# A change to a kernel

A Trainium2 kernel in raw Bass. Each change is traced through the code before it is run; then its result is given, and at the end why.

## The inputs

From the reference program:

~~~python
kernel_name = 'mk_decoder_postln_d2_seqx_r4_e1c7a7'
~~~

The reference program's inputs, by name, type and shape:

~~~text
x: float32 [8, 256, 256]
ctx_1024: float32 [8, 120, 256]
mask_BxSxS2_ik0: int32 [8, 256, 120]
L0_attn_W_Q: float32 [16, 64, 256]
L0_attn_W_K: float32 [16, 64, 256]
L0_attn_W_V: float32 [16, 64, 256]
L0_attn_W_O: float32 [16, 256, 64]
L0_xattn_W: float32 [256, 256]
L0_xattn_b: float32 [256]
L0_ffn_gate_w: float32 [256, 8]
L0_ffn_dense_1_w: float32 [8, 1024, 256]
L0_ffn_dense_1_b: float32 [8, 1024]
L0_ffn_dense_2_w: float32 [8, 256, 512]
L0_ffn_dense_2_b: float32 [8, 256]
L1_attn_Wq: float32 [256, 256]
L1_attn_Wk: float32 [256, 256]
L1_attn_Wv: float32 [256, 256]
L1_attn_gate_w: float32 [256, 256]
L1_attn_gate_b: float32 [256]
L1_attn_p_w: float32 [256, 256]
L1_attn_p_b: float32 [256]
L1_attn_out_w: float32 [256, 256]
L1_attn_out_b: float32 [256]
L1_attn_clock_w: float32 [256, 16]
L1_attn_clock_b: float32 [16]
L1_attn_ln1_g: float32 [256]
L1_attn_ln1_b: float32 [256]
L1_attn_ln2_g: float32 [256]
L1_attn_ln2_b: float32 [256]
L1_attn_mlp_w1: float32 [256, 1024]
L1_attn_mlp_b1: float32 [1024]
L1_attn_mlp_w2: float32 [1024, 256]
L1_attn_mlp_b2: float32 [256]
L1_xattn_Wq: float32 [256, 256]
L1_xattn_Wk: float32 [256, 256]
L1_xattn_Wv: float32 [256, 256]
L1_xattn_Wp: float32 [256, 256]
L1_xattn_bp: float32 [256]
L1_ffn_W_r: float32 [256, 256]
L1_ffn_W_k: float32 [256, 256]
L1_ffn_W_v: float32 [256, 256]
L1_ffn_mu_r: float32 [256]
L1_ffn_mu_k: float32 [256]
~~~

## The kernel

This version passes the check below. Parts that the changes do not touch are left out, as marked.

~~~python
import concourse.bass as bass
from concourse import mybir
from contextlib import ExitStack
import numpy as np
F32 = mybir.dt.float32
I32 = mybir.dt.int32
U32 = mybir.dt.uint32
ALU = mybir.AluOpType
ACT = mybir.ActivationFunctionType
AX = mybir.AxisListType
B, S, D = 8, 256, 256
S2 = 120
P = 128
# ... lines 14 to 16 left out
GT = GB * S
NT = GT // P
# ... lines 19 to 21 left out
E0 = H0 * DH0
# ... lines 23 to 26 left out
EARLY = 3
SLOT_TILES = 2 * B * S // P + NE - 1
SLOTS = SLOT_TILES * P
# ... lines 30 to 38 left out
        self.psum = ctx.enter_context(nc.psum_tensor("bank", [P, 8 * 512], F32))
        self.bank = [self.psum[:, i * 512:(i + 1) * 512] for i in range(8)]
# ... lines 41 to 44 left out
    def sem(self, name):
        s = self.free.pop() if self.free else self.ctx.enter_context(self.nc.semaphore(name))
        self.used.append(s)
        return s
# ... lines 49 to 108 left out
def load_expert(sp, dram, keep, e):
    w1, w2, b1, b2 = keep["experts"]
    done = keep["expload"][e % EARLY]
    sp.dma_start(w1[:, e * W1:(e + 1) * W1].rearrange("p (k n) -> p k n", k=KD),
                 dram["w1"].rearrange("e (k p) n -> e p k n", p=P)[e]).then_inc(done, 16)
    sp.dma_start(w2[:, e * W2:(e + 1) * W2].rearrange("p (k n) -> p k n", k=FC),
                 dram["w2"].rearrange("e (k p) n -> e p k n", p=P)[e]).then_inc(done, 16)
    sp.dma_start(b2[:, e * D:(e + 1) * D], dram["b2"][e:e + 1, :].to_broadcast([P, D])).then_inc(done, 16)
def attention_layers(nc, dram, memory, keep):
    with ExitStack() as ctx:
        sb = memory.take
        bank = memory.bank
        sem = memory.sem
        w1, w2, b1, b2 = keep["experts"]
        ident = keep["ident"]
        wq, wk, wv = (sb([P, KD, E0]) for _ in range(3))
# ... lines 125 to 130 left out
        xg, xt = sb([P, NT, D]), sb([P, KD, GT])
        qt, kt = sb([P, PAIRS0, GT]), sb([P, PAIRS0, GT])
        v = sb([P, NT, E0])
# ... lines 134 to 136 left out
        memory.mark = max(memory.mark, keep["behind"])
        OH = 2 * NT
        turning = sb([P, 2 * OH * P])
        probt = cut(turning, 0, (2, 2, CAUSAL))
        latehots = cut(turning, 0, (OH, 2, P))
        firsthots = sb([P, OH // 2, 2, P])
        weighthots = wv[:, :, :].rearrange("p k (h r n) -> p (k h) r n", r=2, n=P)
        tokenhots = xt[:, :, :].rearrange("p k (h r n) -> p (k h) r n", r=2, n=P)
        zt = sb([P, PAIRS0, GT])
        x1, x1t = sb([P, NT, D]), sb([P, KD, GT])
        mem, memt = sb([S2, GB, D]), sb([P, KD, GB, S2])
        maski, maskf = sb([P, NT, S2], I32), sb([P, NT, S2])
        qx = sb([P, KD, GT])
        probx, probxt = sb([P, NT, S2]), sb([S2, NT, P])
        mxx, negx, sumx, invx = (sb([P, NT]) for _ in range(4))
        x2t = sb([P, KD, GT])
        score8, top8 = sb([P, NT, NE]), sb([P, NT, 8])
        at8 = sb([P, NT, 8], U32)
        gd, ge, gq = (sb([P, NT]) for _ in range(3))
        lane, earlier, ones = sb([P, P]), sb([P, P]), sb([P, P])
        token, expert, number = sb([P, TILES]), sb([P, NT, NE]), sb([P, SLOT_TILES])
        both, running = sb([P, NT, NE]), sb([P, TILES + 1, NE])
        picked, high = sb([P, 2, NT, NE]), sb([P, 2, NT])
        code, low = sb([P, 2, TILES]), sb([P, 2, TILES])
        length, end, spare = sb([P, NE]), sb([P, NE]), sb([P, NE])
        passed = sb([P, SLOT_TILES, NE - 1])
        owner, column = sb([P, SLOT_TILES]), sb([P, SLOT_TILES])
        index, table = sb([P, 1]), sb([P, P])
        ROUND = 1.5 * 2 ** 23
        REGION = B * S // P
        qweights, kweights, vweights = (sem(f"a_{n}weights") for n in "qkv")
        weights, xloaded, loaded, const, rowsout = (sem(f"a_{n}") for n in ("weights", "xloaded", "loaded", "const", "rowsout"))
        chunk, ev_act, ev_dve = sem("chunk"), sem("ev_act"), sem("ev_dve")
        scores, shifted, exped, probs = sem("scores"), sem("shifted"), sem("exped"), sem("probs")
        tposed, tcopied, heads, zcopied = sem("tposed"), sem("tcopied"), sem("heads"), sem("zcopied")
        xmm, qxr, masked, inverted = sem("xmm"), sem("qxr"), sem("masked"), sem("inverted")
        xlogit, xshift, xexp, xtp, xtc = (sem(n) for n in ("xlogit", "xshift", "xexp", "xtp", "xtc"))
        gmm, gread, gdiff, gexp = sem("gmm"), sem("gread"), sem("gdiff"), sem("gexp")
        tables, chosen, counted, ranked = sem("tables"), sem("chosen"), sem("counted"), sem("ranked")
# ... lines 176 to 181 stand in the diff
        FINAL, HALF0 = G - 1, NT // GB
        HEADS, QUERIED, SUMMED, SCORED = (0, 2), (7, 5), (6, 4), (0, 2)
        TURNED1, TURNED2 = (6, 4), (7, 5)
# ... lines 185 to 190 stand in the diff
        LOADS = 3 + GB
        TURN1, QUERIES, LOGITS, TURNX, SUMS, TURN2, GATE = 3, 5, 7, 10, 12, 15, 17
        CHOOSE, COUNT, RANK = 19, 21, 23
        block = ctx.enter_context(nc.Block())
        def tok(t):
            return slice(t * P, (t + 1) * P)
        def batch(b):
            return slice(b * S, (b + 1) * S)
        def tiles_of(b):
            return range(HALF0 * b, HALF0 * b + HALF0)
        def both_of(n):
            return bank[n][:, :].rearrange("p (k n) -> p k n", k=KD)
        def hot(n):
            quarter = OH // 2
            if n < quarter:
                return firsthots[:, n, :, :]
            if n < 3 * quarter:
                return weighthots[:, n - quarter, :, :]
            if n < 4 * quarter:
                return tokenhots[:, n - 3 * quarter, :, :]
            if n < 6 * quarter:
                return latehots[:, n - 4 * quarter, :, :]
            return (firsthots if n < 7 * quarter else tokenhots)[:, n % quarter, :, :]
        def free_after(n):
            return n - 3 * OH + 1 if n < 3 * OH + OH // 2 else n - 2 * OH + 1
        def x2(g, t):
            return keep["x"][:, NT * g + t, :]
        @block.sync
        def _(sp):
            def load_x(g):
                sp.dma_start(xt[:, :, :], dram["xt"].rearrange("(k p) n -> p k n", p=P)[:, :, bass.ts(g, GT)]).then_inc(xloaded, 16)
            def load_rest(g):
                sp.dma_start(xg[:, :, :], dram["x"].rearrange("(g t p) n -> g p t n", p=P, t=NT)[g]).then_inc(loaded, 16)
                sp.dma_start(maski[:, :, :], dram["mask"].rearrange("(g t p) n -> g p t n", p=P, t=NT)[g]).then_inc(loaded, 16)
# ... lines 225 to 232 stand in the diff
            load_rest(0)
            for g in range(G):
                if g + 1 < G:
                    sp.wait_ge(chunk, NCH * g + NCH)
                    load_x(g + 1)
                else:
                    sp.wait_ge(zcopied, UNITS * G)
                    sp.dma_start(b1[:, :, :], dram["b1"].rearrange("p (e c) -> p e c", e=NE)).then_inc(keep["b1load"], 16)
                    for e in range(EARLY - 1):
                        load_expert(sp, dram, keep, e)
                for t in range(NT):
                    sp.wait_ge(n2.normed, NT * g + t + 1)
                    sp.dma_start(dram["x2"].rearrange("(i p) n -> i p n", p=P)[NT * g + t], x2(g, t)).then_inc(rowsout, 16)
                if g + 1 < G:
                    sp.wait_ge(n1.added, NT * g + NT)
                    sp.wait_ge(masked, g + 1)
                    sp.wait_ge(xlogit, NT * g + NT)
                    sp.wait_ge(n2.product, NT * g + NT)
                    load_rest(g + 1)
            sp.wait_ge(placed, OH + OH // 2)
            load_expert(sp, dram, keep, EARLY - 1)
            sp.wait_ge(rowsout, 16 * NT * G)
        @block.gpsimd
        def _(pool):
            pool.memset(ident[:, :], 0.0)
            pool.memset(mask0[:, :], 0.0)
            pool.memset(minus_half[:, :], -0.5)
            pool.memset(eps[:, :], EPS)
            pool.drain()
            pool.affine_select(out=ident[:, :], in_=ident[:, :], compare_op=ALU.not_equal, fill=1.0, base=0,
                               pattern=[[-1, P]], channel_multiplier=1)
            for c in (0, S):
                pool.affine_select(out=mask0[:, c:c + P], in_=mask0[:, c:c + P], compare_op=ALU.is_ge,
                                   fill=-1e10, base=0, pattern=[[-1, P]], channel_multiplier=1)
            pool.drain()
            pool.nop().then_inc(const, 1)
            pool.memset(earlier[:, :], 1.0)
            pool.memset(ones[:, :], 1.0)
# ... lines 271 to 287 left out
            def last_rstd(n, b):
                h = slice(HALF0 * b, HALF0 * b + HALF0)
# ... lines 290 to 293 left out
            for g in range(G):
                for j in range(UNITS):
                    pool.wait_ge(inverted, UNITS * g + j + 1)
                    for t in range(2):
                        c = slice(t * P, t * P + P * (t + 1))
                        part = prob[:, j % SLOTS0, :, c]
                        last = pool.tensor_tensor(part, part, inv[:, j % SLOTS0, :, t:t + 1].to_broadcast([P, 2, P * (t + 1)]), ALU.mult)
                    last.then_inc(probs, 1)
                    if g == FINAL - 1 and j % 4 == 0:
                        pool.wait_ge(ranked, 1)
                        one_hot(j // 4)
                    if g == FINAL and j % 2 == 0:
                        pool.wait_ge(ranked, 2)
                        one_hot(OH // 2 + j // 2)
                if g < FINAL:
                    norm_rstd(pool, g, n1, eps[:, :], minus_half[:, :])
                    norm_rstd(pool, g, n2, eps[:, :], minus_half[:, :])
            one_hot(OH + 4)
            one_hot(OH + 5)
            last_rstd(n1, 0)
            one_hot(OH + 6)
            one_hot(OH + 7)
            pool.wait_ge(ranked, G - 1)
            pool.wait_ge(heads, UNITS * G)
            for n in range(2 * OH, 2 * OH + 6):
                one_hot(n)
            last_rstd(n1, 1)
            one_hot(2 * OH + 6)
            one_hot(2 * OH + 7)
            last_rstd(n2, 0)
            last_rstd(n2, 1)
            pool.wait_ge(ranked, G)
            for n in range(3 * OH, 3 * OH + OH // 2):
                one_hot(n)
            pool.wait_ge(ranked, G + 1)
            for n in range(3 * OH + OH // 2, 4 * OH):
                one_hot(n, both_parts=False)
        @block.tensor
        def _(pe):
            def project(g, c):
                if c == 0:
# ... lines 335 to 340 stand in the diff
                    if c < QK:
                        w, r = (wq if c < PAIRS0 else wk)[:, k, tok(c % PAIRS0)], xt[:, k, :]
                    else:
                        t, h = (c - QK) // 2, (c - QK) % 2
                        w, r = xt[:, k, tok(t)], wv[:, k, h * 512:(h + 1) * 512]
                    last = pe.matmul(bank[c % 2][:, :], w, r, start=k == 0, stop=k == KD - 1)
                last.then_inc(chunk, 1)
            def unit_scores(g, i):
                b, m = i // PAIRS0, i % PAIRS0
                if i >= 2:
                    pe.wait_ge(shifted, UNITS * g + i - 1)
                for t in range(2):
                    for n in range(2):
                        r = slice(DH0 * n, DH0 * n + DH0)
                        last = pe.matmul(bank[SCORES[i % 2][n]][:, t * P:t * P + P * (t + 1)],
                                         kt[r, m, b * S + t * P:b * S + (t + 1) * P],
                                         qt[r, m, b * S:b * S + P * (t + 1)], start=True, stop=True)
                last.then_inc(scores, 1)
            def unit_turn(g, j):
                pe.wait_ge(probs, UNITS * g + j + 1)
                if j >= 1:
                    pe.wait_ge(tcopied, UNITS * g + j)
                for n in range(2):
                    for k, c in enumerate((0, P, S)):
                        last = pe.transpose(bank[2 + n][:, k * P:(k + 1) * P],
                                            prob[:, j % SLOTS0, n, c:c + P], ident[:, :])
                last.then_inc(tposed, 1)
            def unit_heads(g, j):
                b, m = j // PAIRS0, j % PAIRS0
                pe.wait_ge(tcopied, UNITS * g + j + 1)
                if j >= 2:
                    pe.wait_ge(zcopied, UNITS * g + j - 1)
                for k, queries, probs_of in ((0, slice(0, S), slice(0, S)), (1, slice(P, S), slice(S, S + P))):
                    for n in range(2):
                        h = 2 * m + n
                        last = pe.matmul(bank[4 + j % 2][DH0 * n:DH0 * n + DH0, queries], v[:, 2 * b + k, h * DH0:(h + 1) * DH0],
                                         probt[:, j % 2, n, probs_of], start=k == 0, stop=k == 1)
                last.then_inc(heads, 1)
# ... lines 379 to 452 left out
                pe.wait_ge(n1.copied, NT * FINAL + b + 1)
                for c in range(KD):
                    for k in range(KD):
                        last = pe.matmul(both_of(QUERIED[b])[:, c, :], wx[:, k, tok(c)], x1t[:, k, batch(b)], start=k == 0, stop=k == KD - 1)
                last.then_inc(xmm, 1)
            def last_logits(b):
                pe.wait_ge(lastqueries, b + 1)
                pe.wait_ge(lastadded, b + 1)
                for i, t in enumerate(tiles_of(b)):
                    for k in range(KD):
                        last = pe.matmul(bank[HEADS[b]][:, i * S2:(i + 1) * S2], qx[:, k, tok(t)], memt[:, k, b, :],
                                         start=k == 0, stop=k == KD - 1)
                last.then_inc(lastlogits, 1)
            def last_weights(b):
                for i, t in enumerate(tiles_of(b)):
                    pe.wait_ge(xexp, NT * FINAL + t + 1)
                    last = pe.transpose(bank[HEADS[b] + 1][0:S2, tok(i)], probx[:, t, :], ident[:, :])
                last.then_inc(xtp, 1)
            def last_sums(b):
                pe.wait_ge(xtc, NT * FINAL + b + 1)
                for i, t in enumerate(tiles_of(b)):
                    last = pe.matmul(both_of(SUMMED[b])[:, i, :], probxt[:, t, :], mem[:, b, :], start=True, stop=True)
                last.then_inc(lastsums, 1)
            def last_gate(b):
                pe.wait_ge(n2.copied, NT * FINAL + b + 1)
                for i, t in enumerate(tiles_of(b)):
                    for k in range(KD):
                        last = pe.matmul(bank[SCORED[b]][:, i * NE:(i + 1) * NE], x2t[:, k, tok(t)], gate_w[:, k, :],
                                         start=k == 0, stop=k == KD - 1)
                last.then_inc(gmm, 1)
            def last_count(b):
                first = NT * FINAL + HALF0 * b
                counts = bank[SUMMED[b]]
                pe.wait_ge(chosen, FINAL + b + 1)
                pe.matmul(counts[:, 0:HALF0 * NE], earlier[:, :], both[:, HALF0 * b:HALF0 * b + HALF0, :].rearrange("p t e -> p (t e)"),
                          start=True, stop=False)
                last = pe.matmul(counts[:, 0:HALF0 * NE], ones[:, :], running[:, first:first + HALF0, :].rearrange("p t e -> p (t e)"),
                                 start=False, stop=True)
# ... lines 491 to 496 stand in the diff
            for g in range(G):
                pe.wait_ge(ev_act, HALF * (g + 1))
                pe.wait_ge(ev_dve, HALF * (g + 1))
                if g >= 1:
                    pe.wait_ge(n2.copied, NT * g)
                    pe.wait_ge(n2.added, NT * g)
                    pe.wait_ge(gread, g)
                    pe.wait_ge(ranked, g)
                for i in range(UNITS + 4):
                    if i < UNITS:
                        unit_scores(g, i)
                    if g == FINAL and i == UNITS:
                        pe.wait_ge(zcopied, UNITS * g + PAIRS0)
                        pe.wait_ge(shifted, UNITS * g + UNITS - 1)
                        last_output(0)
                        last_output(1)
                    if g == FINAL and i == UNITS + 2:
                        pe.wait_ge(shifted, UNITS * g + UNITS)
                        last_turn(n1, 0, lambda t: x1[:, t, :], TURNED1[0])
                    if 3 <= i < UNITS + 3:
                        unit_turn(g, i - 3)
                    if i >= 4:
                        unit_heads(g, i - 4)
                if g == FINAL:
                    break
                pe.wait_ge(zcopied, UNITS * g + UNITS)
                if g == 0:
                    pe.wait_ge(weights, 4 * 16)
                for t in range(NT):
                    if t >= 2:
                        pe.wait_ge(n1.added, NT * g + t - 1)
                    for m in range(PAIRS0):
                        last = pe.matmul(bank[6 + t % 2][:, 0:D], zt[:, m, tok(t)], wo[:, m, :],
                                         start=m == 0, stop=m == PAIRS0 - 1)
                    last.then_inc(n1.product, 1)
                for c in range(NCH + 1):
                    if c == TURN1:
                        turn(g, n1, lambda t: x1[:, t, :], (2, 3))
# ... lines 535 to 562 left out
            last_turn(n1, 1, lambda t: x1[:, t, :], TURNED1[1])
# ... lines 564 to 574 left out
            last_gate(1)
            last_count(1)
            place(3 * OH, 4 * OH)
            pe.wait_ge(gathered, 1)
            pe.wait_ge(selected, 1)
            pe.matmul(bank[0][:, 0:SLOT_TILES], table[:, :], passed[:, :, 0], start=True, stop=True).then_inc(sourced, 1)
        def target(c):
            if c < QK:
                return (qt if c < PAIRS0 else kt)[:, c % PAIRS0, :]
            c -= QK
            return v[:, c // 2, (c % 2) * 512:(c % 2 + 1) * 512]
        @block.scalar
        def _(act):
            def leave(g, c):
                act.wait_ge(chunk, NCH * g + c + 1)
                act.activation(target(c), bank[c % 2][:, :], ACT.Copy).then_inc(ev_act, 1)
            def rows_copy(g, n, banks, out):
                for t in range(NT):
                    act.wait_ge(n.turned, NT * g + t + 1)
                    act.activation(out[:, :, tok(t)], bank[banks[t % 2]][:, 0:D].rearrange("p (k n) -> p k n", k=KD),
                                   ACT.Copy).then_inc(n.copied, 1)
            def last_rows(n, b, source, out):
                act.wait_ge(n.turned, NT * FINAL + b + 1)
                act.activation(out[:, :, batch(b)], both_of(source), ACT.Copy).then_inc(n.copied, 1)
            def last_queries(b):
                act.wait_ge(xmm, KD * FINAL + b + 1)
                act.activation(qx[:, 0, batch(b)], both_of(QUERIED[b])[:, 0, :], ACT.Identity, bias=bx[:, 0:1])
                act.activation(qx[:, 1, batch(b)], both_of(QUERIED[b])[:, 1, :], ACT.Identity, bias=bx[:, 1:2]).then_inc(lastqueries, 1)
            def last_exponentials(b):
                for t in tiles_of(b):
                    act.wait_ge(xshift, NT * FINAL + t + 1)
                    act.activation(probx[:, t, :], probx[:, t, :], ACT.Exp, bias=negx[:, t:t + 1],
                                   accum_out=sumx[:, t:t + 1]).then_inc(xexp, 1)
            def last_weights(b):
                act.wait_ge(xtp, NT * FINAL + b + 1)
                act.activation(probxt[:, HALF0 * b:HALF0 * b + HALF0, :],
                               bank[HEADS[b] + 1][0:S2, 0:HALF0 * P].rearrange("p (t n) -> p t n", t=HALF0), ACT.Copy).then_inc(xtc, 1)
            def last_gate(b):
# ... lines 613 to 618 stand in the diff
                for i in range(UNITS + 5):
                    if i < UNITS:
                        act.wait_ge(shifted, UNITS * g + i + 1)
                        for n in range(2):
                            for t in range(2):
                                c = slice(t * P, t * P + P * (t + 1))
                                last = act.activation(prob[:, i % SLOTS0, n, c], prob[:, i % SLOTS0, n, c], ACT.Exp,
                                                      bias=negmax[:, i % SLOTS0, n, t:t + 1], scale=DH0 ** -0.5,
                                                      accum_out=rowsum[:, i % SLOTS0, n, t:t + 1])
                        last.then_inc(exped, 1)
                    j = i - 5
                    if 0 <= j < UNITS:
                        b, m = j // PAIRS0, j % PAIRS0
                        act.wait_ge(heads, UNITS * g + j + 1)
                        act.activation(zt[:, m, b * S:(b + 1) * S], bank[4 + j % 2][:, 0:S], ACT.Copy).then_inc(zcopied, 1)
                    if g == FINAL and j == UNITS - 3:
                        last_rows(n1, 0, TURNED1[0], x1t)
                if g == FINAL:
                    break
                if g == 0:
                    act.wait_ge(weights, 4 * 16)
                for c in range(NCH + 1):
                    if c == TURN1:
                        rows_copy(g, n1, (2, 3), x1t)
                    if c == QUERIES:
                        act.wait_ge(xmm, KD * g + 1)
                        act.activation(qx[:, 0, :], bank[4][:, :], ACT.Identity, bias=bx[:, 0:1]).then_inc(qxr, 1)
                    if c == LOGITS:
                        for t in range(NT):
                            act.wait_ge(xshift, NT * g + t + 1)
                            act.activation(probx[:, t, :], probx[:, t, :], ACT.Exp, bias=negx[:, t:t + 1],
                                           accum_out=sumx[:, t:t + 1]).then_inc(xexp, 1)
                    if c == TURNX:
                        for t in range(NT):
                            act.wait_ge(xtp, NT * g + t + 1)
                            act.activation(probxt[:, t, :], bank[2 + t % 2][0:S2, 0:P], ACT.Copy).then_inc(xtc, 1)
                    if c == TURN2:
                        rows_copy(g, n2, (6, 7), x2t)
# ... lines 657 to 673 left out
        def _(dve):
# ... lines 675 to 677 left out
            def choose(g, b=None):
                own = slice(0, NT) if b is None else slice(HALF0 * b, HALF0 * b + HALF0)
                tiles = slice(NT * g + own.start, NT * g + own.stop)
# ... lines 681 to 693 left out
            def rank(g, b=None):
                own = slice(0, NT) if b is None else slice(HALF0 * b, HALF0 * b + HALF0)
                tiles, number = slice(NT * g + own.start, NT * g + own.stop), own.stop - own.start
# ... lines 697 to 754 left out
                for t in tiles_of(b):
                    dve.tensor_scalar(out(t), n.y[:, t, :], n.mv[:, t, 0:1], n.inv[:, t:t + 1],
                                      ALU.subtract, ALU.mult).then_inc(n.normed, 1)
            def last_max(b):
                dve.drain()
                dve.wait_ge(lastlogits, b + 1)
                for i, t in enumerate(tiles_of(b)):
                    dve.tensor_tensor_reduce(out=probx[:, t, :], in0=bank[HEADS[b]][:, i * S2:(i + 1) * S2], in1=maskf[:, t, :],
                                             scale=1.0, scalar=-3e38, op0=ALU.add, op1=ALU.max, accum_out=mxx[:, t:t + 1])
                    dve.drain()
                    dve.tensor_scalar(negx[:, t:t + 1], mxx[:, t:t + 1], -1.0, None, ALU.mult).then_inc(xshift, 1)
            def last_sums(b):
                h = slice(HALF0 * b, HALF0 * b + HALF0)
                dve.wait_ge(xexp, NT * FINAL + HALF0 * b + HALF0)
                dve.reciprocal(invx[:, h], sumx[:, h])
                dve.drain()
                dve.wait_ge(lastsums, b + 1)
                for i, t in enumerate(tiles_of(b)):
                    dve.scalar_tensor_tensor(n2.y[:, t, :], both_of(SUMMED[b])[:, i, :], invx[:, t:t + 1], x1[:, t, :], ALU.mult, ALU.add)
                    last_statistics(n2, t)
            def last_gate(b):
                h = slice(HALF0 * b, HALF0 * b + HALF0)
                dve.wait_ge(gmm, FINAL + b + 1)
                dve.tensor_copy(score8[:, h, :], bank[SCORED[b]][:, 0:HALF0 * NE].rearrange("p (t e) -> p t e", t=HALF0))
                dve.drain()
                for t in tiles_of(b):
                    dve.max(top8[:, t, :], score8[:, t, :])
                dve.drain()
                for t in tiles_of(b):
                    dve.max_index(at8[:, t, :], top8[:, t, :], score8[:, t, :])
                dve.tensor_tensor(gd[:, h], top8[:, h, 1], top8[:, h, 0], ALU.subtract).then_inc(gdiff, 1)
                dve.drain()
                dve.tensor_copy(keep["at"][:, NT * FINAL + HALF0 * b:NT * FINAL + HALF0 * b + HALF0, :], at8[:, h, 0:2])
            def last_shares(b):
                h, tiles = slice(HALF0 * b, HALF0 * b + HALF0), slice(NT * FINAL + HALF0 * b, NT * FINAL + HALF0 * b + HALF0)
                first, second = (keep["weight"][:, tiles, r] for r in range(2))
                dve.wait_ge(gexp, FINAL + b + 1)
                dve.tensor_scalar(gq[:, h], ge[:, h], 1.0, None, ALU.add)
                dve.drain()
# ... lines 794 to 799 stand in the diff
            for g in range(G):
                dve.wait_ge(loaded, 16 * LOADS * (g + 1))
                dve.tensor_scalar(maskf[:, :, :], maski[:, :, :], -1.0, 1e9, ALU.add, ALU.mult).then_inc(masked, 1)
                for i in range(UNITS + 3):
                    if i < UNITS:
                        dve.wait_ge(scores, UNITS * g + i + 1)
                        if i >= SLOTS0:
                            dve.wait_ge(tposed, UNITS * g + i - SLOTS0 + 1)
                        for n in range(2):
                            for t in range(2):
                                c = slice(t * P, t * P + P * (t + 1))
                                dve.tensor_tensor_reduce(out=prob[:, i % SLOTS0, n, c], in0=bank[SCORES[i % 2][n]][:, c], in1=mask0[:, c],
                                                         scale=1.0, scalar=-3e38, op0=ALU.add, op1=ALU.max,
                                                         accum_out=mx[:, i % SLOTS0, n, t:t + 1])
                        dve.drain()
                        dve.tensor_scalar(negmax[:, i % SLOTS0, :, :], mx[:, i % SLOTS0, :, :], -DH0 ** -0.5, None,
                                          ALU.mult).then_inc(shifted, 1)
                    j = i - 1
                    if 0 <= j < UNITS:
                        dve.wait_ge(exped, UNITS * g + j + 1)
                        dve.reciprocal(inv[:, j % SLOTS0, :, :], rowsum[:, j % SLOTS0, :, :]).then_inc(inverted, 1)
                    if g == FINAL and i == UNITS:
                        last_output(0)
                        last_output(1)
                    if g == FINAL and i == UNITS + 1:
                        last_rows(n1, 0, lambda t: x1[:, t, :])
                    j = i - 3
                    if 0 <= j < UNITS:
                        dve.wait_ge(tposed, UNITS * g + j + 1)
                        if j >= 2:
                            dve.wait_ge(heads, UNITS * g + j - 1)
                        dve.tensor_copy(probt[:, j % 2, :, :], turned).then_inc(tcopied, 1)
                if g == FINAL:
                    break
                for t in range(NT):
                    dve.wait_ge(n1.product, NT * g + t + 1)
                    dve.tensor_tensor(n1.y[:, t, :], bank[6 + t % 2][:, 0:D], xg[:, t, :], ALU.add).then_inc(n1.added, 1)
                    norm_tile_stats(dve, g, n1, t)
                for c in range(NCH + 1):
                    if c == TURN1 - 2:
                        norm_rows(dve, g, n1, lambda t: x1[:, t, :])
# ... lines 841 to 853 left out
                    if c == SUMS:
# ... lines 855 to 857 left out
                        for t in range(NT):
                            dve.wait_ge(n2.product, NT * g + t + 1)
                            dve.scalar_tensor_tensor(n2.y[:, t, :], bank[4 + t % 2][:, 0:D], invx[:, t:t + 1], x1[:, t, :],
# ... lines 861 to 891 left out
            last_rows(n1, 1, lambda t: x1[:, t, :])
# ... lines 893 to 915 left out
def expert_layer(nc, dram, memory, keep):
    with ExitStack() as ctx:
        sb = memory.take
        bank = memory.bank
        sem = memory.sem
# ... lines 921 to 940 left out
        def _(sp):
            for e in range(NE):
# ... lines 943 to 947 left out
                if e + EARLY < NE:
                    load_expert(sp, dram, keep, e + EARLY)
            for name in ("bm1", "cols", "rope", "parity"):
                part = keep["l_" + name]
                sp.dma_start(part[:, :] if name in ("bm1", "parity") else part[:, :, :], dram[name]).then_inc(keep["rows"], 16)
            sp.dma_start(keep["l_brow"][:, :, :], dram["rows"].rearrange("(o r) n -> o r n", o=1).to_broadcast([P, 3, D])).then_inc(keep["rows"], 16)
            for name in ("wgate", "wclock", "wpp", "wqk", "wv1"):
                sp.dma_start(keep["l_" + name][:, :, :], dram[name].rearrange("(k p) n -> p k n", p=P)).then_inc(keep["early"], 16)
        @block.gpsimd
        def _(pool):
            def gather(j):
                pool.indirect_dma_start(rows[:, j % 2, :], None, dram["x2"][:, :],
# ... lines 960 to 974 left out
            for done in keep["cleared"]:
                pool.sem_clear(done)
# ... lines 977 to 1033 left out
        def _(act):
# ... lines 1035 to 1055 left out
            for j in range(SLOT_TILES):
# ... lines 1057 to 1063 left out
                act.dma_start(dram["y2"].rearrange("(j p) n -> p j n", p=P)[:, j, :], y[:, j % 2, :]).then_inc(ystored[j % 2], 16)
# ... lines 1065 to 1106 left out
def last_layers(nc, dram, memory, keep):
    with ExitStack() as ctx:
        sb = memory.take
        bank = memory.bank
        psum = memory.psum
        sem = memory.sem
# ... lines 1113 to 1131 left out
        HALF = NT // 2
# ... lines 1133 to 1138 left out
        xn, xnt = cut(rows_in, 0, (NT, D)), cut(rows_in, 1024, (KD, GT))
        va = sb([P, NT, H1, 32])
        gating = sb([P, 7 * 1024])
        gsum, gabs, csum, cabs, clog, pexps, qfac = (cut(gating, 1024 * i, (KD, GT)) for i in range(7))
        ktm, qt = cut(gating, 2048, (2, KD * GT)), cut(gating, 4096, (KD, GT))
        h5, h5t = sb([P, NT, D]), sb([P, KD, GT])
# ... lines 1145 to 1148 left out
        es, ut = cut(heads, 0, (4, 2, CAUSAL)), cut(heads, 3072, (4, GT))
        og, ogt = cut(heads, 0, (NT, D)), cut(heads, 1024, (KD, GT))
        firstsq = h5[:, :, :].rearrange("p (a b) d -> p a (b d)", a=2)
        x1 = sb([P, NT, D])
        m1t = sb([P, MC, GT])
        x4t, zxt = h5t, sb([P, KD, GT])
# ... lines 1155 to 1157 left out
        xr, xk, rl, rs = (cut(mixer, 1024 * i, dims) for i, dims in enumerate(((KD, GT), (KD, GT), (KD, GT), (NT, D))))
        sm, pxt = cut(mixer, 0, (NT, HX * S2)), cut(mixer, 1920, (NT, HX * P), S2)
        lastsm, lastpxt = cut(heads, 0, (NT, HX * S2)), cut(heads, 1920, (NT, HX * P), S2)
        lastxr, lastxk, lastrl, lastrs = (cut(gating, 1024 * i, dims) for i, dims in enumerate(((KD, GT), (KD, GT), (KD, GT), (NT, D))))
# ... lines 1162 to 1188 left out
        def tok(t):
            return slice(t * P, (t + 1) * P)
# ... lines 1191 to 1194 left out
        def value(g, n, t):
            return x1[:, t, :] if n is n5 else x(g, t)
        def rows_of(b):
            return slice(HALF * b, HALF * b + HALF)
        def batch(b):
            return slice(b * S, (b + 1) * S)
        def both(n, b):
            return bank[n][:, :].rearrange("p (c n) -> p c n", c=2)
        def tiles_of(b):
            return slice(0, NT) if b is None else slice(HALF * b, HALF * b + HALF)
# ... lines 1205 to 1222 left out
        def _(sp):
            def load(done, pairs):
                for dst, src in pairs:
                    sp.dma_start(dst[:, :, :], dram[src].rearrange("(k p) n -> p k n", p=P)).then_inc(done, 16)
# ... lines 1227 to 1229 left out
            def store(g):
                for t in range(NT):
                    sp.wait_ge(n8.normed, NT * g + t + 1)
                    sp.dma_start(dram["out"].rearrange("(i p) n -> i p n", p=P)[NT * g + t], x(g, t)).then_inc(stored, 16)
            for p in range(PERIODS):
# ... lines 1235 to 1237 left out
                if a is not None:
                    if a >= 1:
                        sp.wait_ge(xvm, GB * a)
                    for b in range(GB):
                        sp.dma_start(memt[:, :, b * S2:(b + 1) * S2], dram["ctxt"].rearrange("(g b) (k p) s -> g b p k s", b=GB, p=P)[a, b]).then_inc(loaded, 16)
            store(G - 3)
            store(OTHER)
            for t in range(NT):
                sp.wait_ge(n9.normed, t + 1)
                sp.dma_start(dram["out"].rearrange("(i p) n -> i p n", p=P)[NT * LAST + t], x(LAST, t)).then_inc(stored, 16)
            sp.wait_ge(stored, 16 * NT * G)
        @block.gpsimd
        def _(pool):
            def gather(g):
# ... lines 1252 to 1254 left out
                for n in (r * NT + t for t in range(NT) for r in range(2)):
                    pool.indirect_dma_start(back[:, n, :], None, dram["y2"][:, :],
# ... lines 1257 to 1280 left out
            def add_rest(g):
                pool.tensor_tensor(keep["x"][:, bass.ts(g, NT), :], keep["x"][:, bass.ts(g, NT), :], x1[:, :, :], ALU.add).then_inc(biased1, 1)
            def rstd(g, n, b):
                h = slice(HALF * b, HALF * b + HALF)
# ... lines 1285 to 1297 left out
            add_rows(0, 0, lambda t: x1[:, t, :]).then_inc(biased0, 1)
# ... lines 1299 to 1309 left out
            for p in range(1, PERIODS):
# ... lines 1311 to 1341 left out
                if a is not None:
                    pool.wait_ge(n4.normed, NT * a + NT)
                    for q in range(1, NT + 1):
                        pool.wait_ge(s1m, PAIRS1 * a + 2 * q + 2)
                        for t in (2 * (q - 1) % NT, 2 * (q - 1) % NT + 1):
                            if q <= HALF:
                                last = pool.tensor_tensor(x1[:, t, :], x(a, t), brow[:, 0, :], ALU.add)
# ... lines 1349 to 1391 left out
        def _(pe):
# ... lines 1393 to 1426 left out
            def scores(g, units):
# ... lines 1428 to 1432 left out
                for part, keys, queries in ((slice(0, S), 0, slice(b * S, (b + 1) * S)),
                                            (slice(S, S + P), P, slice(b * S + P, (b + 1) * S))):
                    for n in (2 * (j % 2) + o for j in units for o in range(2)):
                        r = slice(32 * n, 32 * n + 32)
                        k0 = m * GT + b * S + keys
                        last = pe.matmul(bank[n][:, part], ktm[r, odd, k0:k0 + P], qt[r, m, queries], start=True, stop=True)
                last.then_inc(s1, len(units))
            def weighted(g, q):
# ... lines 1441 to 1444 left out
                for k, queries, probs in ((0, slice(0, S), slice(0, S)), (1, slice(P, S), slice(S, S + P))):
# ... lines 1446 to 1449 left out
            def context_scores(g, b, banks=(6, 7)):
                if b >= 1 and banks == (6, 7) and g < OTHER:
                    pe.wait_ge(xe, GB * g + b)
                for i in range(HALF):
                    t = HALF * b + i
                    for h in range(HX):
                        r = slice(DHX * (h % 2), DHX * (h % 2) + DHX)
# ... lines 1457 to 1881 left out
        def _(act):
            act.wait_ge(rows, NR * 16)
            def turned_rows(src):
                return src[:, :].rearrange("p (t k n) -> p k t n", t=HALF, k=KD)
            def half(dst, b):
                return dst[:, :, b * S:(b + 1) * S].rearrange("p k (t n) -> p k t n", t=HALF)
            def affine_copy(g, n, b, src, dst, gain, bias):
                act.wait_ge(n.turned, 2 * g + b + 1)
                for k in range(KD):
                    last = act.activation(half(dst, b)[:, k, :, :], turned_rows(src)[:, k, :, :], ACT.Identity,
# ... lines 1892 to 1970 left out
            def first_forms(b):
                part = batch(b)
# ... lines 1973 to 1976 left out
                act.activation(gabs[:, :, part], gabs[:, :, part], ACT.Exp, scale=-1.0)
                first_rectified(b, 3, csum, cabs)
                act.drain()
                act.activation(gabs[:, :, part], gabs[:, :, part], ACT.Ln, bias=ones[:, 0:1]).then_inc(lgate, 1)
                act.activation(cabs[:, :, part], cabs[:, :, part], ACT.Exp, scale=-1.0)
                first_p_rows(b, 4)
                act.drain()
                act.activation(qfac[:, :, part], cabs[:, :, part], ACT.Identity, bias=ones[:, 0:1])
                act.activation(clog[:, :, part], cabs[:, :, part], ACT.Ln, bias=ones[:, 0:1]).then_inc(uready, 1)
# ... lines 1986 to 1996 left out
            def first_gate(b):
                part = batch(b)
                act.wait_ge(clr, b + 1)
                act.activation(gabs[:, :, part], gsum[:, :, part], ACT.Exp, scale=-1.0)
                act.drain()
                act.activation(gabs[:, :, part], gabs[:, :, part], ACT.Ln, bias=tiny[:, :])
                act.drain()
                act.activation(gabs[:, :, part], gabs[:, :, part], ACT.Exp, scale=-1.0).then_inc(ginv, 1)
            def first_factors(b):
                part, heads_of = batch(b), slice(HALF * 32 * b, HALF * 32 * b + HALF * 32)
# ... lines 2007 to 2009 left out
                act.activation(qfac[:, :, part], qfac[:, :, part], ACT.Ln, bias=tiny[:, :]).then_inc(lsum, 1)
# ... lines 2011 to 2013 left out
                act.activation(qfac[:, :, part], qfac[:, :, part], ACT.Exp, scale=-1.0).then_inc(qfr, 1)
# ... lines 2015 to 2035 left out
            for p in range(1, PERIODS):
# ... lines 2037 to 2079 left out
                if a is not None:
                    act.wait_ge(pmaxed, gates_of(a) + 1)
                    for c in range(KD * GB):
                        part = pexps[:, c // GB, c % GB * S:(c % GB + 1) * S]
                        last = act.activation(part, part, ACT.Exp, bias=pmax[:, c:c + 1])
# ... lines 2085 to 2237 left out
        def _(dve):
# ... lines 2239 to 2268 left out
            def mix(g, mu, dst):
                dve.wait_ge(apart, g + 1)
                for k in range(KD):
                    last = dve.scalar_tensor_tensor(dst[:, k, :].rearrange("p (b s) -> p b s", b=GB),
# ... lines 2273 to 2275 left out
            def sums(dst, first, second, op0):
                for m in range(KD):
                    for b in range(GB):
                        part = slice(b * S, (b + 1) * S)
                        last = dve.tensor_tensor_scan(dst[:, m, part], ones[:, :] if first is None else first[:, m, part],
                                                      second[:, m, part], 0.0, op0, ALU.add)
# ... lines 2282 to 2306 left out
            def context_scale(g, b, sm=sm):
                h = slice(HALF * b, HALF * b + HALF)
# ... lines 2309 to 2314 left out
            def divide(g, t):
                dve.wait_ge(ttp, NT * g + t + 1)
                part = bank[t % 2][:, :].rearrange("p (h d) -> p h d", d=32)
                dve.reciprocal(rden[:, t, :], part[:, :, DH1])
                dve.drain()
                dve.tensor_tensor(og[:, t, :].rearrange("p (h d) -> p h d", d=DH1), part[:, :, 0:DH1],
# ... lines 2321 to 2415 left out
            def first_norms(b):
                part = slice(HALF * 32 * b, HALF * 32 * b + HALF * 32)
                dve.drain()
                dve.tensor_scalar(ss[:, part], ss[:, part], 1e-24, None, ALU.max).then_inc(ssready, 1)
# ... lines 2420 to 2425 left out
            def first_rotations(b):
                dve.wait_ge(rnr, b + 1)
                for t in range(NT)[rows_of(b)]:
                    dve.wait_ge(swung, t + 1)
                    part = firstrb[:, t, :].rearrange("p (h d) -> p h d", d=DH1)
                    dve.tensor_tensor(part, part, rn[:, t * 32:(t + 1) * 32].unsqueeze(2).to_broadcast([P, 32, DH1]),
# ... lines 2432 to 2471 left out
            for p in range(1, PERIODS):
# ... lines 2473 to 2532 left out
                if a is not None:
# ... lines 2534 to 2540 left out
                    for t in range(NT):
                        dve.wait_ge(swung, NT * a + t + 1)
                        part = rb[:, t, :].rearrange("p (h d) -> p h d", d=DH1)
                        dve.tensor_tensor(part, part, rn[:, t * 32:(t + 1) * 32].unsqueeze(2).to_broadcast([P, 32, DH1]),
# ... lines 2545 to 2598 left out
            def last_mix(b):
                dve.wait_ge(lastapart, b + 1)
                for mu, dst in ((MUK, lastxk), (MUR, lastxr)):
                    for k in range(KD):
                        last = dve.scalar_tensor_tensor(dst[:, k, batch(b)], lastrl[:, k, batch(b)], cols[:, mu, k:k + 1],
# ... lines 2604 to 2608 left out
            def last_result(b, source):
                h = slice(NT * LAST + HALF * b, NT * LAST + HALF * b + HALF)
# ... lines 2611 to 2638 left out
            def older_result(b):
                h = slice(NT * OTHER + HALF * b, NT * OTHER + HALF * b + HALF)
# ... lines 2641 to 2687 left out
def decoder(nc, dram):
    with ExitStack() as ctx:
# ... lines 2690 to 2713 left out
        attention_layers(nc, dram, memory, keep)
        keep["cleared"] = memory.used[kept:]
        memory.mark, memory.limit = keep["behind"], Memory.WORDS - 6016
        expert_layer(nc, dram, memory, keep)
        memory.free = keep["cleared"]
        memory.mark = last
        last_layers(nc, dram, memory, keep)
def laid_out(a):
# ... lines 2722 to 2734 left out
    return {
        "x": x, "xt": t(x), "mask": a["mask_BxSxS2_ik0"].reshape(B * S, S2),
        "ctx": a["ctx_1024"], "ctxt": a["ctx_1024"].transpose(0, 2, 1),
        "wq0": t(a["L0_attn_W_Q"].reshape(E0, D)), "wk0": t(a["L0_attn_W_K"].reshape(E0, D)),
        "wv0": t(a["L0_attn_W_V"].reshape(E0, D)), "wo0": a["L0_attn_W_O"].transpose(0, 2, 1).reshape(E0, D),
# ... lines 2740 to 2756 left out
def kernel(**inputs):
# ... lines 2758 to 2760 left out
    arrays, dram = {}, {}
    for name, a in laid_out({k: np.asarray(v) for k, v in inputs.items()}).items():
        a = np.ascontiguousarray(a)
        arrays[f"in_{name}"] = a
        dram[name] = nc.dram_tensor(f"in_{name}", a.shape, mybir.dt.from_np(a.dtype), kind="ExternalInput").ap()
    dram["x2"] = nc.dram_tensor("x2_rows", (B * S, D), F32, kind="Internal").ap()
    dram["y2"] = nc.dram_tensor("y2_slots", (SLOTS, D), F32, kind="Internal").ap()
    dram["out"] = nc.dram_tensor("out_x", (B * S, D), F32, kind="ExternalOutput").ap()
    decoder(nc, dram)
    result = run_bass_kernel_spmd(nc, [arrays], core_ids=[0])
    return result.results[0]["out_x"].reshape(B, S, D)
~~~

## The check

Each version is built for the chip and then run in the instruction-level simulator with its race detector on. The run must end, and the outputs must be finite and agree with the reference within bounds. A version can fail by a data race, a semaphore race, a deadlock, NaN or inf, wrong values, a read of memory that it has not written, or a refusal by the build. The simulator fills memory that was never written with NaN and refuses most reads of bytes that still belong to an earlier tile. The race detector takes semaphore waits and drains, with what follows from them, as order. Queue order serves between TensorE's matmuls and transposes, except in the row-tile case below; on another engine it does not order a compute instruction's write after an earlier compute instruction's read, whatever the distance. It also counts as data races, when nothing orders them, two engines on one PSUM bank and 32-partition quadrant, reads included; two matmuls from different row tiles of one tiling mode into one bank and quadrant; and two Pool instructions in which different Q7 cores both read or both write the same 16 partitions, the cores being counted from each operand's start partition. A wait on an engine's compute instruction covers its earlier compute instructions. Most reads of SBUF or PSUM bytes last written under another tensor's name are refused, padding included.

## Change 1, to the kernel above

~~~diff
--- before.py
+++ after.py
@@ -176,6 +176,7 @@
         hotlow, hothigh, lasthigh, placed, gathered, selected, sourced = (sem(n) for n in (
             "hotlow", "hothigh", "lasthigh", "placed", "tabled", "selected", "sourced"))
         n1, n2 = Norm(memory, "n1"), Norm(memory, "n2")
+        filled = sem("a_filled")
         lastturned, lastqueries, lastadded, lastlogits, lastsums = (sem(f"a_last{n}") for n in (
             "turned", "queries", "added", "logits", "sums"))
         UNITS = GB * PAIRS0
@@ -185,6 +186,7 @@
         SCORES = ((0, 1), (6, 7))
         turned = memory.psum[:, 1024:2048].rearrange("p (b n) -> p b n", b=2)[:, :, 0:CAUSAL]
         QK = 2 * PAIRS0
+        FIRSTQ = 2 * P
         VC = NT * (E0 // 512)
         NCH = QK + VC
         HALF = NCH // 2
@@ -225,8 +227,11 @@
                 sp.dma_start(mem[:, :, :], dram["ctx"].rearrange("(g b) s n -> g s b n", b=GB)[g]).then_inc(loaded, 16)
                 for b in range(GB):
                     sp.dma_start(memt[:, :, b, :], dram["ctxt"].rearrange("(g b) (k p) s -> g b p k s", b=GB, p=P)[g, b]).then_inc(loaded, 16)
-            load_x(0)
-            for dst, src, done in ((wq, dram["wq0"], qweights), (wk, dram["wk0"], kweights), (wv, dram["wv0"], vweights),
+            def load_queries(part):
+                sp.dma_start(wq[:, :, part], dram["wq0"].rearrange("(k p) n -> p k n", p=P)[:, :, part]).then_inc(qweights, 16)
+            load_queries(slice(0, FIRSTQ))
+            load_queries(slice(FIRSTQ, E0))
+            for dst, src, done in ((wk, dram["wk0"], kweights), (wv, dram["wv0"], vweights),
                                    (wo, dram["wo0"], weights), (wx, dram["wx0"], weights), (gate_w, dram["gate"], weights)):
                 sp.dma_start(dst[:, :, :], src.rearrange("(k p) n -> p k n", p=P)).then_inc(done, 16)
             sp.dma_start(bx[:, :], dram["bx0"]).then_inc(weights, 16)
@@ -335,6 +340,8 @@
                     pe.wait_ge(xloaded, 16 * g + 16)
                 if g == 0 and c in (0, PAIRS0, QK):
                     pe.wait_ge({0: qweights, PAIRS0: kweights, QK: vweights}[c], 16)
+                if g == 0 and c == FIRSTQ // P:
+                    pe.wait_ge(qweights, 32)
                 if HALF * g + c // 2 >= 1:
                     pe.wait_ge((ev_act, ev_dve)[c % 2], HALF * g + c // 2)
                 for k in range(KD):
@@ -491,6 +498,9 @@
                 if b == GB - 1:
                     last = pe.matmul(counts[:, HALF0 * NE:HALF0 * NE + NE], ones[:, :], running[:, TILES, :], start=True, stop=True)
                 last.then_inc(counted, 1)
+            pe.wait_ge(filled, 1)
+            for n in range(5):
+                pe.matmul(bank[2][:, 0:S], x1[:, 0, 0:P], x1[:, 0, :], start=True, stop=True)
             pe.wait_ge(const, 1)
             for c in range(NCH):
                 project(0, c)
@@ -613,6 +623,7 @@
                 h = slice(HALF0 * b, HALF0 * b + HALF0)
                 act.wait_ge(gdiff, FINAL + b + 1)
                 act.activation(ge[:, h], gd[:, h], ACT.Exp).then_inc(gexp, 1)
+            act.dma_start(xt[:, :, :], dram["xt"].rearrange("(k p) n -> p k n", p=P)[:, :, 0:GT]).then_inc(xloaded, 16)
             for c in range(0, NCH, 2):
                 leave(0, c)
             for g in range(G):
@@ -794,6 +805,7 @@
                 dve.reciprocal(first, gq[:, h])
                 dve.drain()
                 dve.tensor_tensor(second, first, ge[:, h], ALU.mult)
+            dve.memset(x1[:, 0, :], 1.0).then_inc(filled, 1)
             dve.wait_ge(const, 1)
             for c in range(1, NCH, 2):
                 leave(0, c)
~~~

### Trace

1. The diff, hunk by hunk.
 - Names: adds semaphore `filled = sem("a_filled")` after `n1, n2`.
 - Constants: adds `FIRSTQ = 2 * P`, that is 256 columns.
 - sync block: removes `load_x(0)`. The single `wq` load becomes `load_queries(slice(0, 256))` and `load_queries(slice(256, E0))`, each `.then_inc(qweights, 16)`. The loop keeps `wk`, `wv`, `wo`, `wx`, `gate_w`.
 - `project`: the `c == 0` wait on `qweights` stays at 16, and a wait for 32 is added at `c == FIRSTQ // P`, that is c = 2.
 - tensor block: `wait_ge(filled, 1)` and five matmuls into `bank[2][:, 0:S]` from `x1[:, 0, :]`, ahead of `wait_ge(const, 1)`.
 - scalar block: the first `xt` load is now issued by `act`, with +16 on `xloaded`.
 - vector block: `dve.memset(x1[:, 0, :], 1.0).then_inc(filled, 1)` comes first.

2. `filled`. It has one increment, by the memset, and one wait, for 1. The memset waits on nothing before it, so the tensor wait is met. It comes from `memory.sem` and so joins `memory.used`. The `pool.sem_clear(done)` loop in the expert layer clears `keep["cleared"] = memory.used[kept:]`. The line that sets `kept` is left out. The one wait on `filled` runs at the very head of the tensor queue, long before any clear. The extra semaphore moves the order of later `free.pop()` calls by one, which changes identities only.

3. The warm-up matmuls. `x1` is `sb([P, NT, D])` in F32 with D = 256. The stationary operand is [128, 128] and the moving one [128, 256]. The output is 256 fp32 columns, 1 KiB, inside one 2 KiB bank. The memset writes all 256 columns of tile 0 of `x1`, and every matmul reads only those. Are they the first write before read? `filled` at 1 orders the memset before the reads, so no unwritten bytes are read.

4. Does bank 2 collide with anything? The next users are the `unit_turn` transposes into `bank[2 + n]`, on the same engine. Queue order serves between TensorE instructions that are not on different row tiles, and these all start at partition 0 with 128 rows. The vector engine reads bank 2 through `turned` only after `wait_ge(tposed, UNITS * g + j + 1)`, an increment of a later tensor instruction, which covers the warm-up. Each warm-up matmul has `start=True`, and its results are never used.

5. Is `x1[:, 0, :]` rewritten while the matmuls still read it? The next printed writer is `norm_rows(dve, g, n1, lambda t: x1[:, t, :])`, which follows vector waits on `n1.product`. Those are tensor increments issued far behind the warm-up, so the read is finished. The memset is ahead of it on the vector queue, with drains and waits between. No race is found here.

6. The moved `xt` load. It is issued from `act`, which is HWDGE as from `sync`, with a plain copy and no cast. The source slice `[:, :, 0:GT]` equals `bass.ts(0, GT)`. The tensor block waits `xloaded` at 16. The second load, `load_x(1)`, is issued only after `sp.wait_ge(chunk, NCH)`, and those chunks follow the wait for 16. So the two increments of `xloaded` are never in flight together although they come from different queues. The wait for 16 can be met only by the first. The order against later writes to `xt` is the same chain.

7. The split `wq` load. The bytes: columns 0 to 255 of each k by the first DMA, 256 to E0-1 by the second. They are disjoint and cover the tile. Operand shapes are `[P, KD, 256]` on both sides of the first DMA and `[P, KD, 768]` on both sides of the second, with contiguous last dimension. The projection for c in range(PAIRS0) reads `wq[:, k, tok(c)]`: c = 0 reads columns 0 to 127, c = 1 reads 128 to 255, c = 2 reads 256 to 383. The wait for 32 at c = 2 is met only when both loads have given all their increments, so c = 2 to the last query chunk are covered.

8. The wait for 16 at c = 0. Which increments can meet it? `load_queries(slice(0, FIRSTQ))` and `load_queries(slice(FIRSTQ, E0))` are issued back to back by `sp`, with no wait between. Both add 16 to `qweights`. Could the first load be assumed to finish first, being on the same queue? The Trainium skill's DMA page says completion is not FIFO per issuing engine. It also states that a DMA's 16 counts come from up to 16 engines finishing independently, and that two DMAs in flight on one semaphore let a wait for the first one's total pass early, filled by the second one's counts. It asks for one semaphore per in-flight slot.

9. By numbers: twelve counts from the first load and four from the second make 16. The tensor block then passes `wait_ge(qweights, 16)` while some partitions of columns 0 to 255 are still unwritten, and the c = 0 matmul reads them. Nothing else orders that read: `xloaded`, `const` and `filled` come from other instructions. The second load has no dependence on the wait for 16 either, so its increment is unordered with that wait. This is a wait that different increments can meet.

10. Do other shared semaphores in the code do the same, which would show that such a wait is tolerated? `loaded` is awaited at `16 * LOADS * (g + 1)`, the whole group, and the next group is issued only after `masked` and others. `weights` is awaited at `4 * 16`, the full total of `wo`, `wx`, `gate_w` and `bx`. `rowsout` is awaited at `16 * NT * G`. `ystored[j % 2]` is split by slot. `qweights`, `kweights` and `vweights` had one load each before the change. So the printed code takes no partial wait with two loads in flight, and the new wait for 16 stands alone.

11. Deadlock? The tensor block waits on `filled`, `const`, `xloaded` and `qweights`; all producers issue without waiting on the tensor engine. The totals 32 and 16 are reachable.

12. Weighing. The warm-up, the moved `xt` load and `filled` all close. The partial wait on `qweights` does not: it is at the first chunk of the run, before any result. The unordered read of `wq` is the consequence of it and would be a data race in its own right, but the fault sits at the semaphore wait itself, on every schedule, since the second load's increment is ordered neither after that wait nor after the first load's increment. The forecast is a semaphore race on `qweights`.

Verdict before the run: it fails with a semaphore race (chance of passing: 6 in 100).

### Result

The version failed with a semaphore race.

~~~text
SemaphoreRace: PE (I-505) waits for semaphore $107 a_qweights >= 16, which can be met by SP (I-52) (incremented it to 16) and also by SP (I-53) (incremented it to 32): on hardware the wait may pass after either.
~~~

## Trying a fix

Steps 8 and 9 found this fault. PE (I-505) is the wait for `a_qweights` >= 16 at c = 0; SP (I-52) and SP (I-53) are the two `load_queries` calls. Each part needs its own semaphore, so that neither count can stand in for the other while both loads stay in flight.

~~~diff
--- before.py
+++ after.py
@@ -177,5 +177,5 @@
             "hotlow", "hothigh", "lasthigh", "placed", "tabled", "selected", "sourced"))
         n1, n2 = Norm(memory, "n1"), Norm(memory, "n2")
-        filled = sem("a_filled")
+        filled, restqueries = sem("a_filled"), sem("a_restqueries")
         lastturned, lastqueries, lastadded, lastlogits, lastsums = (sem(f"a_last{n}") for n in (
             "turned", "queries", "added", "logits", "sums"))
@@ -228,8 +228,8 @@
                 for b in range(GB):
                     sp.dma_start(memt[:, :, b, :], dram["ctxt"].rearrange("(g b) (k p) s -> g b p k s", b=GB, p=P)[g, b]).then_inc(loaded, 16)
-            def load_queries(part):
-                sp.dma_start(wq[:, :, part], dram["wq0"].rearrange("(k p) n -> p k n", p=P)[:, :, part]).then_inc(qweights, 16)
-            load_queries(slice(0, FIRSTQ))
-            load_queries(slice(FIRSTQ, E0))
+            def load_queries(part, done):
+                sp.dma_start(wq[:, :, part], dram["wq0"].rearrange("(k p) n -> p k n", p=P)[:, :, part]).then_inc(done, 16)
+            load_queries(slice(0, FIRSTQ), qweights)
+            load_queries(slice(FIRSTQ, E0), restqueries)
             for dst, src, done in ((wk, dram["wk0"], kweights), (wv, dram["wv0"], vweights),
                                    (wo, dram["wo0"], weights), (wx, dram["wx0"], weights), (gate_w, dram["gate"], weights)):
@@ -342,5 +342,5 @@
                     pe.wait_ge({0: qweights, PAIRS0: kweights, QK: vweights}[c], 16)
                 if g == 0 and c == FIRSTQ // P:
-                    pe.wait_ge(qweights, 32)
+                    pe.wait_ge(restqueries, 16)
                 if HALF * g + c // 2 >= 1:
                     pe.wait_ge((ev_act, ev_dve)[c % 2], HALF * g + c // 2)
~~~

`qweights` again has one load and one wait for 16, and `restqueries` has the same before c = 2, the first chunk that reads columns from 256 on. Every query chunk stays covered. The new risk is one more semaphore against the 256 on the core, of which some are reserved, and a further shift in which ones the later layers reuse; the left-out lines hide the total. A later fault behind the first is possible, but the trace closes the warm-up and the moved load. Chance of passing: 90 in 100.

The patched version passed the check.

The run confirms that with `restqueries` the race is gone and that the added semaphore fits; the patched version was not run on a chip. The patch cures the fault and gives up only one more semaphore: both loads may still be in flight together. A wait for `qweights` at 32 at c = 0 would also do, but would hold the first chunk for both loads. The warm-up and the moved `xt` load were not tested alone.

## Why change 1 failed

The deciding rule is printed in the message and matches the Trainium skill's DMA page: a wait must not be one that different unordered increments can meet. Before the change, one load of the whole of `wq` gave `qweights` its only 16 counts, so the wait for 16 stood for every column.

A chip could read stale weights: the DMA page records stale partitions, in one test program on trn2, when two DMAs in flight share one semaphore. This kernel on a chip: not run.

The trace in hindsight. Steps 8 and 9 decided it, and they hold. Recounted: 256 columns cover c = 0 and c = 1, the second part starts at c = 2, and `weights` has four loads for `4 * 16`.

Step 2 left open the line that sets `kept`, and the finding does not rest on it. The patched version keeps the five warm-up matmuls, `filled` and the `xt` load on `act` unchanged, and it passed, so the check found no fault in what steps 2 to 6 had closed. No second fault was named.

To carry over. When one DMA is split into several on the same semaphore, look for a wait at less than their full sum while more than one may be in flight; issue order on one queue does not say whose counts meet it. Give each part that is awaited alone its own semaphore, or order the later part's increment after that wait or after the increments that the wait counts.
